# A change to a kernel

A Trainium2 kernel in raw Bass. Each change is traced through the code before it is run; then its result is given, and at the end why.

## The inputs

From the reference program:

~~~python
kernel_name = 'mk_gnn_resnorm_d4_gnn_r16_31a1ea'
~~~

The reference program's inputs, by name, type and shape:

~~~text
x: float32 [3125, 64]
src: int32 [103125]
dst: int32 [103125]
edge_attr_16: float32 [103125, 16]
edge_type_16: int32 [103125]
edge_type_4: int32 [103125]
edge_weight1: float32 [103125, 1]
L0_gnn_We: float32 [16, 64]
L0_gnn_be: float32 [64]
L0_gnn_W1: float32 [64, 64]
L0_gnn_b1: float32 [64]
L0_gnn_W2: float32 [64, 64]
L0_gnn_b2: float32 [64]
L1_gnn_We1: float32 [64, 128]
L1_gnn_as_e1: float32 [8, 16]
L1_gnn_ad_e1: float32 [8, 16]
L1_gnn_b_e1: float32 [128]
L1_gnn_bn1_g: float32 [128]
L1_gnn_bn1_b: float32 [128]
L1_gnn_We2: float32 [128, 256]
L1_gnn_as_e2: float32 [8, 32]
L1_gnn_ad_e2: float32 [8, 32]
L1_gnn_b_e2: float32 [32]
L1_gnn_Wd1: float32 [32, 128]
L1_gnn_as_d1: float32 [8, 16]
L1_gnn_ad_d1: float32 [8, 16]
L1_gnn_b_d1: float32 [128]
L1_gnn_bn2_g: float32 [128]
L1_gnn_bn2_b: float32 [128]
L1_gnn_Wd2: float32 [128, 512]
L1_gnn_as_d2: float32 [8, 64]
L1_gnn_ad_d2: float32 [8, 64]
L1_gnn_b_d2: float32 [64]
L2_gnn_W: float32 [4, 64, 64]
L2_gnn_b: float32 [4, 64]
L2_gnn_w_ih: float32 [192, 64]
L2_gnn_w_hh: float32 [192, 64]
L2_gnn_b_ih: float32 [192]
L2_gnn_b_hh: float32 [192]
L3_gnn_weight: float32 [16, 64, 64]
~~~

## The kernel

This version passes the check below. Parts that the changes do not touch are left out, as marked.

~~~python
from contextlib import ExitStack
import concourse.bass as bass
from concourse import mybir
ALU = mybir.AluOpType
ACT = mybir.ActivationFunctionType
AX = mybir.AxisListType.X
F32 = mybir.dt.float32
I32 = mybir.dt.int32
BF16 = mybir.dt.bfloat16
N, E, D = 3125, 103125, 64
NB = 25
NP = NB * 128
ACW = NP + 128
NS = 31
# ... lines 15 to 17 left out
SP, SL = 116, 896
K = 13
NG = NT // K
BIG = 1.0e30
# ... lines 22 to 24 left out
SW = 128 * NS
# ... lines 26 to 28 left out
SPL = 4064
class Sig:
    def __init__(self, sem, step=1):
        self.sem, self.step, self.sent, self.taken = sem, step, 0, 0
    def one(self):
        self.sent += self.step
        return self.sem, self.step
    def now(self):
        return self.sem, self.sent
    def next(self):
        self.taken += self.step
        return self.sem, self.taken
def build(nc, I, out):
    with ExitStack() as ctx:
        ctx.enter_context(nc.allow_non_contiguous_dma(reason="bias columns"))
        v, a, t, g, s = nc.vector, nc.scalar, nc.tensor, nc.gpsimd, nc.sync
        def sb(name, shape, dt=F32):
            return ctx.enter_context(nc.sbuf_tensor(name, shape, dt))
        def sig(name):
            return Sig(ctx.enter_context(nc.semaphore(name)))
        def dsig(name):
            return Sig(ctx.enter_context(nc.semaphore(name)), 16)
        def dram(name, shape, dt=F32):
            return nc.dram_tensor(name, shape, dt).ap()
        ps = [ctx.enter_context(nc.psum_tensor(f"ps{i}", [128, 512], F32)) for i in range(8)]
        V, A, T = sig("dve_done"), sig("act_done"), sig("pe_done")
        t2v, t2a, a2v = sig("pe_for_dve"), sig("pe_for_act"), sig("act_for_dve")
        const = sig("pool_consts")
        ident = sb("ident", [128, 128])
        iota = sb("iota", [128, 128])
        ones = sb("ones", [1, 128])
# ... lines 60 to 83 left out
        onec = sb("onec", [128, 1])
# ... lines 85 to 88 left out
        relS = small[:, 208:240]
# ... lines 90 to 100 left out
        edge_d = dram("edge_d", (128 * NTP, 8))
        cnt_d = dram("cnt_d", (NS << 21, 1), BF16)
        cnt4 = cnt_d.rearrange("(b p j c) o -> b p (j c o)", b=NS, p=128, c=128)
        key_d = dram("key_d", (SP, SL))
        flag_d = dram("flag_d", (4096, 2))
# ... lines 106 to 111 left out
        ctil = arena[:, 13234:13234 + NT].bitcast(I32)
        et4S = arena[0:SP, 14040:14040 + SL].bitcast(I32)
        krow = [ACC[:, ACW * (1 + j):ACW * (1 + j) + 2 * K * 128] for j in range(2)]
        zero = arena[:, 14950:15750].bitcast(BF16)
        types_in, key_out = dsig("types_in"), dsig("key_out")
        krow_in = [dsig("krow0_in"), dsig("krow1_in")]
        filled, flag0, flagged, counted = dsig("cnt_filled"), dsig("flag_zeroed"), dsig("flagged"), dsig("counted")
        counted_ready = sig("counts_ready")
# ... lines 120 to 126 stand in the diff
            for e in (v, a, t, g, s):
                for x in (V, A, T):
                    if x.sent:
                        e.wait_ge(*x.now())
                for x in (t2v, t2a, a2v):
                    if x.sent:
                        e.wait_ge(*x.now())
        def rv(x):
            return x[:, ::-1]
        HALVES = ((0, 403), (403, NT))
        def vector_scan(dst, src, back, init):
            v.wait_ge(*V.now())
            if back:
                v.tensor_tensor_scan(out=rv(dst), data0=rv(ne[:, :]), data1=rv(src), initial=init,
                                     op0=ALU.mult, op1=ALU.add).then_inc(*V.one())
            else:
                v.tensor_tensor_scan(out=dst, data0=ns[:, :], data1=src, initial=init,
                                     op0=ALU.mult, op1=ALU.add).then_inc(*V.one())
        def vector_carry(ends, back):
# ... lines 146 to 148 left out
            v.tensor_copy(cmp_, ends).then_inc(*V.one())
            mark["ends", back] = V.now()
            v.wait_ge(*t2v.next())
# ... lines 152 to 154 left out
            if back:
                v.tensor_tensor_scan(out=rv(cr[:, 0:SP - 1]), data0=rv(frow[0:1, 1, 1:SP]), data1=rv(er[:, 1:SP]),
                                     initial=0.0, op0=ALU.mult, op1=ALU.add).then_inc(*V.one())
            else:
                v.tensor_tensor_scan(out=cr[:, 1:SP], data0=frow[0:1, 0, 0:SP - 1], data1=er[:, 0:SP - 1],
                                     initial=0.0, op0=ALU.mult, op1=ALU.add).then_inc(*V.one())
            mark["carried", back] = V.now()
            v.wait_ge(*t2v.next())
            v.tensor_copy(res, ps[6][0:SP, 0:1]).then_inc(*V.one())
            return res
        def vector_prep():
            v.memset(ones[:, :], 1.0).then_inc(*V.one())
            v.memset(onec[:, :], 1.0).then_inc(*V.one())
            v.memset(ACC[:, 0:8 * SL], 0.0).then_inc(*V.one())
            v.memset(ACC[:, 8 * SL:8 * SL + 8 * NTP], -BIG).then_inc(*V.one())
# ... lines 170 to 175 left out
            v.tensor_tensor(out=ns[:, :], in0=dstS[:, 1:SL + 1], in1=dstS[:, 0:SL], op=ALU.is_equal).then_inc(*V.one())
            v.tensor_tensor(out=ne[:, :], in0=dstS[:, 1:SL + 1], in1=dstS[:, 2:SL + 2], op=ALU.is_equal).then_inc(*V.one())
# ... lines 178 to 181 left out
            v.wait_ge(*t2v.next())
            for i, (lo, hi) in enumerate(HALVES):
                v.tensor_tensor(out=rel[:, lo:hi], in0=dstT[:, lo:hi], in1=ps[i][:, 0:hi - lo],
                                op=ALU.subtract).then_inc(*V.one())
            v.tensor_reduce(out=cfl[:, 0:1], in_=ns[:, :], axis=AX, op=ALU.min).then_inc(*V.one())
            v.tensor_reduce(out=cfl[:, 1:2], in_=ne[:, :], axis=AX, op=ALU.min).then_inc(*V.one())
            v.wait_ge(*V.now())
            for k in range(2):
                v.tensor_copy(cb[:, 8 * k:8 * k + 8], cfl[:, k:k + 1].to_broadcast([SP, 8])).then_inc(*V.one())
            mark["cb"] = V.now()
            v.wait_ge(*t2v.next())
            v.tensor_copy(frow[:, 0:2, :].rearrange("h a p -> h (a p)"), ps[2][0:8, 0:2 * SP]).then_inc(*V.one())
            v.wait_ge(srcs_in.sem, 16)
            v.tensor_tensor(out=sf, in0=srcS, in1=dstS[:, 1:SL + 1], op=ALU.is_equal).then_inc(*V.one())
# ... lines 196 to 200 left out
            v.tensor_tensor(out=sa_, in0=sa_, in1=sb_, op=ALU.subtract).then_inc(*V.one())
# ... lines 202 to 206 left out
            v.reciprocal(sb_, sb_).then_inc(*V.one())
# ... lines 208 to 212 left out
            for c0, m in ((0, 4), (4, 3)):
                v.wait_ge(*t2v.next())
# ... lines 215 to 221 left out
        def vector_keys():
# ... lines 223 to 225 left out
            v.tensor_tensor(out=k3, in0=d3, in1=d3[:, :, 0:1].to_broadcast([SP, 7, 128]),
                            op=ALU.subtract).then_inc(*V.one())
# ... lines 228 to 282 left out
        def vector_segments(j):
# ... lines 284 to 288 left out
            v.tensor_tensor(out=flags, in0=dseg[b][:, 0:n, 1:129], in1=dseg[b][:, 0:n, 0:128],
                            op=ALU.is_equal).then_inc(*V.one())
            v.wait_ge(*V.now())
            v.tensor_scalar(flags, flags, -1.0, BIG, ALU.add, ALU.mult).then_inc(*V.one())
# ... lines 293 to 306 left out
        def sync_multiplicity(gi):
# ... lines 308 to 312 left out
            if gi % 2 == 0:
# ... lines 314 to 316 left out
                s.dma_start(krow[p % 2], row.partition_broadcast(128)).then_inc(*krow_in[p % 2].one())
                s.dma_start(cnt4[gi // 2][:, 0:2 * HALF * 128].rearrange("p (r c) -> p r c", r=8),
                            zero.unsqueeze(1).to_broadcast([128, 8, 1600])).then_inc(*filled.one())
        def tensor_prep():
            t.wait_ge(*const.now())
            t.wait_ge(*mark["brow"])
            for i, (lo, hi) in enumerate(HALVES):
                mm = t.matmul(ps[i][:, 0:hi - lo], ones[0:1, 0:128], brow[:, lo:hi], start=True, stop=True)
            mm.then_inc(*t2v.one())
            t.wait_ge(*mark["cb"])
            for k in range(2):
                mm = t.transpose(ps[2][0:8, SP * k:SP * (k + 1)], cb[:, 8 * k:8 * k + 8], ident[0:SP, 0:SP])
            mm.then_inc(*t2v.one())
            cmp_, cr = small[0:SP, 236:237], small[0:1, SP:2 * SP]
            for back in (False, True):
                t.wait_ge(*mark["ends", back])
# ... lines 333 to 336 left out
            for c0, m in ((0, 4), (4, 3)):
                for c in range(c0, c0 + m):
                    mm = t.transpose(ps[c0 // 4][:, SP * (c - c0):SP * (c - c0) + SP],
# ... lines 340 to 376 left out
        def vector_add_windows(gi, FA, o, added, banks):
            regs = vector_windows(gi)
            for c, (k0, m) in enumerate(CHUNKS):
                bk = (NC_ * gi + c) % banks
                v.wait_ge(o["mm"].sem, NC_ * gi + c + 1)
                for i in range(m):
# ... lines 383 to 386 left out
                    add = v.tensor_tensor(out=win, in0=win, in1=ps[bk][0:FA, 128 * i:128 * i + 128], op=ALU.add)
# ... lines 388 to 395 left out
                    g.wait_ge(o["mm"].sem, NC_ * (gi - nb + 1))
# ... lines 397 to 404 left out
                v.wait_ge(o["mm"].sem, NC_ * (gi - 1))
# ... lines 406 to 408 left out
        def tensor_products(gi, msg, oh, FA, o, added, banks):
            b = gi % 2
            for c, (k0, m) in enumerate(CHUNKS):
# ... lines 412 to 414 left out
                for i in range(m):
                    mm = t.matmul(ps[u % banks][0:FA, 128 * i:128 * i + 128], msg[:, k0 + i, :], oh[b][:, k0 + i, :],
# ... lines 417 to 461 left out
        def tensor_to_T():
            t.wait_ge(*mark["normed"])
            for j, b0 in enumerate(range(0, NB, 4)):
# ... lines 465 to 467 left out
                for b in range(b0, b0 + nb):
                    mm = t.transpose(ps[j % 4][0:D, 128 * (b - b0):128 * (b - b0) + 128], xn[:, b, :], ident[:, :])
                mm.then_inc(*t2v.one())
        def vector_add_transposed():
            for j, b0 in enumerate(range(0, NB, 8)):
                nb = min(8, NB - b0)
                v.wait_ge(*t2v.next())
# ... lines 475 to 477 left out
        def tensor_add_transposed(src):
            for j, b0 in enumerate(range(0, NB, 8)):
                nb = min(8, NB - b0)
                for b in range(b0, b0 + nb):
                    mm = t.transpose(ps[j % 4][:, D * (b - b0):D * (b - b0) + D], src[0:D, 128 * b:128 * b + 128],
                                     ident[0:D, 0:D])
                mm.then_inc(*t2v.one())
# ... lines 485 to 535 left out
        def scalar_l0():
            a.wait_ge(*mark["l0_ready"])
            for gi in range(NG):
                b, q = gi % 2, gi % GB0
                if gi >= 2:
                    a.wait_ge(o_l0["mm"].sem, NC_ * (gi - 1))
                a.wait_ge(*mark["l0_pre", gi])
                a.activation(mb[b][:, :, 0:64], gb0[q], ACT.Relu).then_inc(*o_l0["msg"].one())
        def tensor_l0():
            t.wait_ge(*w0.now())
            for gi in range(NG):
# ... lines 547 to 550 left out
                for k in range(K):
                    mm = t.matmul(ps[6 + k // 8][:, 64 * (k % 8):64 * (k % 8) + 64], ea[b][:, 128 * k:128 * k + 128],
                                  We, start=True, stop=True)
                mm.then_inc(*eam.one())
# ... lines 555 to 557 left out
        def sync_w0():
            s.dma_start(We[0:16, :], I["L0_gnn_We"][:, :]).then_inc(*w0.one())
            s.dma_start(We[16:17, :], I["L0_gnn_be"].unsqueeze(0)).then_inc(*w0.one())
            s.dma_start(W1, I["L0_gnn_W1"][:, :]).then_inc(*w0.one())
            s.dma_start(W2, I["L0_gnn_W2"][:, :]).then_inc(*w0.one())
            s.dma_start(b1, I["L0_gnn_b1"].unsqueeze(1)).then_inc(*w0.one())
            s.dma_start(b2, I["L0_gnn_b2"].partition_broadcast(128)).then_inc(*w0.one())
# ... lines 565 to 586 left out
        def sync_weights(kin, C, W_in, as_in, ad_in):
            HC = 8 * C
            s.dma_start(wl[0:kin, 0:HC], W_in[:, :]).then_inc(*gat_w.one())
            for o, x in ((512, as_in), (1024, ad_in)):
                s.dma_start(wl[:, o:o + HC], x.rearrange("h c -> (h c)").partition_broadcast(128)).then_inc(*gat_w.one())
        def vector_l0_end():
# ... lines 593 to 596 left out
            v.tensor_tensor(out=cum, in0=cum, in1=deg, op=ALU.subtract).then_inc(*V.one())
            mark["cum"] = V.now()
            v.wait_ge(*t2v.next())
# ... lines 600 to 610 left out
            v.tensor_scalar(fpair[:, :, 1], low[:, :], 0.0, None, ALU.is_equal).then_inc(*V.one())
# ... lines 612 to 614 left out
            for j, b0 in enumerate(range(0, NB, 8)):
                nb = min(8, NB - b0)
                v.wait_ge(*t2v.next())
# ... lines 618 to 621 left out
        def scalar_l0_end():
            for i, (c, w) in enumerate(CHP):
                a.wait_ge(*t2a.next())
                a.activation(xT[0:D, c:c + w], ps[i % 2][0:D, 0:w], ACT.Gelu, bias=b1).then_inc(*A.one())
                mark["gelu", i] = A.now()
        def tensor_l0_end():
# ... lines 628 to 633 left out
            for b in range(NB):
                mm = t.matmul(ps[7][:, b:b + 1], cum[:, 128 * b:128 * b + 128], one64, start=True, stop=True)
            mm.then_inc(*t2v.one())
            t.wait_ge(*mark["gelu", len(CHP) - 1])
            for j, b0 in enumerate(range(0, NB, 8)):
# ... lines 639 to 641 left out
                for b in range(b0, b0 + nb):
                    mm = t.matmul(ps[2 + j % 2][:, D * (b - b0):D * (b - b0) + D], xT[0:D, 128 * b:128 * b + 128], W2,
                                  start=True, stop=True)
                mm.then_inc(*t2v.one())
        EARLY, BESIDE, MERGED, LATE = 25, 48, NS, 24
        def scatter_counts(c0, c1):
            for c in range(c0, c1):
                g.indirect_dma_start(
                    out=cnt_d, out_offset=bass.IndirectOffsetOnAxis(ap=cidx[:, c:c + 1], axis=0),
                    in_=cval[:, c:c + 1], in_offset=None).then_inc(*counted.one())
        def gpsimd_flags():
            g.wait_ge(*flag0.now())
            g.wait_ge(*mark["fslot"])
            for b in range(NB):
                g.indirect_dma_start(
                    out=flag_d, out_offset=bass.IndirectOffsetOnAxis(ap=node[:, b:b + 1], axis=0),
# ... lines 658 to 667 left out
        sync_weights(64, 16, I[L + "We1"], I[L + "as_e1"], I[L + "ad_e1"])
        barrier()
        packed, eT, mxT = sig("gat_packed"), sig("gat_eT"), sig("gat_maxT")
        logit, prob, wready = sig("gat_logit"), sig("gat_prob"), sig("gat_weighted")
        tile_mm, tile_oh, tile_out = sig("gat_tile_mm"), sig("gat_tile_oh"), sig("gat_tile_out")
        lists_g = [dsig("gat_lists0"), dsig("gat_lists1")]
        gat_d, gat_sc, gat_b = (dsig(f"gat_{x}") for x in ("dd", "sc", "bias"))
# ... lines 675 to 681 stand in the diff
        A5 = ACC[:, :].rearrange("p (i n) -> p i n", i=5)
# ... lines 683 to 688 stand in the diff
            s.dma_start(frs, flag_d[0:SPL, 0:1].rearrange("s o -> o s")).then_inc(*flag_in.one())
            s.dma_start(grs, flag_d[0:SPL, 1:2].rearrange("s o -> o s")).then_inc(*flag_in.one())
# ... lines 691 to 701 stand in the diff
                v.tensor_tensor_scan(out=nrow, data0=onec[0:1, 0:1].to_broadcast([1, SPL]), data1=frs, initial=-1.0,
                                     op0=ALU.mult, op1=ALU.add).then_inc(*V.one())
            elif gi == 5:
                v.tensor_tensor(out=frs[:, 0:SPL - 1], in0=frs[:, 0:SPL - 1], in1=grs[:, 1:SPL],
                                op=ALU.add).then_inc(*V.one())
            elif gi == 7:
                v.wait_ge(*V.now())
# ... lines 709 to 731 stand in the diff
        def gat(name, kin, C, dst, following, bn):
            HC = 8 * C
            RW = HC + 8
            M, NPL, MX = PLANES[C]
            RS = M * NPL
            mxc = M * (NPL - 1) + MX
            nout = 128 if dst is None else C
# ... lines 739 to 743 left out
            ht = dram(name + "_h", (NP, RW))
            dtb = dram(name + "_d", (NP, 8))
# ... lines 746 to 753 left out
            ini_d = dram(name + "_ini", (896, 8))
            sdt_d = edge_d.rearrange("(e q) h -> e (q h)", e=128)
            layer = "abcd".index(name)
            p0, p1 = EARLY + (BESIDE + MERGED) * layer, NT - BESIDE - MERGED - LATE
            tm0, to0, tq0 = tile_mm.sent, tile_oh.sent, tile_out.sent
            pk0, et0, mx0, lg0, pb0, wr0 = (x.sent for x in (packed, eT, mxT, logit, prob, wready))
            sc_0, sd_0, tn0, to_0, hot0, smm0, sad0 = (
                x.sent for x in (scale_mm, scaled, turned, turn_out, slot_hot, slot_mm, slot_add))
# ... lines 762 to 782 left out
            def vector_table():
                v.wait_ge(*weights)
                v.wait_ge(*V.now())
                for k, vec in ((0, av), (1, dv)):
# ... lines 787 to 789 left out
                    v.tensor_reduce(out=wa[:, 8 * k:8 * k + 8], in_=pr.rearrange("p (h c) -> p h c", h=8),
                                    axis=AX, op=ALU.add).then_inc(*V.one())
                mark["wa"] = V.now()
                v.wait_ge(*t2v.next())
# ... lines 794 to 797 left out
                for i, (b0, n) in enumerate(chunks):
                    if i % 2:
                        v.wait_ge(*t2v.next())
# ... lines 801 to 803 left out
                v.memset(ACC[:, 0:NPL * SPL], 0.0).then_inc(*V.one())
# ... lines 805 to 808 left out
                v.wait_ge(*t2v.next())
# ... lines 810 to 812 left out
            def scalar_table():
                for i, (b0, n) in enumerate(chunks):
                    if i % 2 == 0:
                        a.wait_ge(*t2a.next())
# ... lines 817 to 820 left out
            def tensor_table():
                t.wait_ge(*weights)
                t.wait_ge(*mark["wa"])
                for b in range(NB):
                    mm = t.matmul(ps[4][:, 16 * b:16 * b + 16], xT[0:kin, 128 * b:128 * b + 128], wa,
                                  start=True, stop=True)
                mm.then_inc(*t2v.one())
                for i, (b0, n) in enumerate(chunks):
                    if i >= 7:
                        t.wait_ge(*mark["row_h", i - 7])
                    for b in range(b0, b0 + n):
                        mm = t.matmul(ps[BK[i % 7]][:, HC * (b - b0):HC * (b - b0 + 1)], xT[0:kin, 128 * b:128 * b + 128],
                                      w, start=True, stop=True)
                    mm.then_inc(*(t2v if i % 2 else t2a).one())
# ... lines 835 to 838 left out
                t.transpose(ps[4][:, 448:504], fw[0:56, :], ident[0:56, 0:56]).then_inc(*t2v.one())
# ... lines 840 to 854 left out
            RT = 32 if C == 64 else 48
# ... lines 856 to 881 left out
            def vector_edge_onehot(c, n):
                h, k = half_no[c], c % OHT
                if h >= OHT // 8:
                    v.wait_ge(tile_mm.sem, tm0 + set_of(c - OHT + 7))
                v.tensor_tensor(out=ohr[:, k:k + n, :], in0=count.unsqueeze(1).to_broadcast([128, n, 128]),
                                in1=rel[:, c:c + n].unsqueeze(2).to_broadcast([128, n, 128]),
                                op=ALU.is_equal).then_inc(*tile_oh.one())
# ... lines 889 to 894 left out
            def vector_edge_logits(gi):
# ... lines 896 to 913 left out
                v.tensor_tensor(out=e, in0=e, in1=ml[0:r, :], op=ALU.subtract).then_inc(*logit.one())
            def vector_edge_weights(gi):
# ... lines 916 to 919 left out
                v.tensor_tensor(out=wk, in0=pC[:, 0:8 * n].rearrange("p (k h) -> p k h", h=8),
                                in1=wsT[:, c:c + n].unsqueeze(2).to_broadcast([128, n, 8]), op=ALU.mult).then_inc(*V.one())
# ... lines 922 to 950 left out
            def scalar_exp(gi):
# ... lines 952 to 954 left out
                a.activation(e, e, ACT.Exp).then_inc(*prob.one())
# ... lines 956 to 962 left out
            def scalar_slots(tile, reg):
                last = tile % S == S - 1 or tile == NT - 1
                if tile % S == 0:
                    a.wait_ge(tile_mm.sem, tm0 + set_of(tile))
                    if tile:
                        a.wait_ge(tile_out.sem, tq0 + set_of(tile) - 1)
# ... lines 969 to 972 left out
                if C == 64:
                    a.activation(win[:, 0:4, bass.ds(reg, 128)], pl[0].rearrange("p (i c) -> p i c", c=128),
                                 ACT.Copy)
                    a.activation(win[:, 4, bass.ds(reg, 128)], pl[1], ACT.Copy).then_inc(*(tile_out if last else A).one())
                else:
                    a.activation(win[:, 0:NPL, bass.ds(reg, 128)], pl[0].rearrange("p (i c) -> p i c", c=128),
                                 ACT.Copy).then_inc(*(tile_out if last else A).one())
# ... lines 980 to 991 left out
            def tensor_turn_scores(gi):
# ... lines 993 to 996 left out
                t.transpose(eR[0:8 * n, :], sc[:, b, 0:8 * n], ident[:, :]).then_inc(*eT.one())
            def tensor_turn_back(gi):
# ... lines 999 to 1003 left out
                t.transpose(pC[:, 0:r], et[0:r, b, :], ident[0:r, 0:r]).then_inc(*mxT.one())
            def tensor_tile(tile):
# ... lines 1006 to 1008 left out
                if tile % S == 0 and tile >= R * S:
                    t.wait_ge(tile_out.sem, tq0 + set_of(tile) - R)
                pl, oh = planes(tile), ohr[:, tile % OHT, :]
                for i in range(NPL):
                    o = pl[i // 4][:, 128 * (i % 4):128 * (i % 4) + 128]
                    mm = t.matmul(o, gbr[:, tile % RT, M * i:M * i + M], oh, start=True, stop=True)
                if tile % S == S - 1 or tile == NT - 1:
                    mm.then_inc(*tile_mm.one())
# ... lines 1017 to 1029 left out
            def gpsimd_pass():
                g.wait_ge(*tab.now())
                for gi in range(NGR):
                    c0, n = GR[gi]
                    for c in range(c0, c0 + n):
                        if c >= RT and c % S == 0:
                            g.wait_ge(tile_mm.sem, tm0 + set_of(c - RT))
                        g.indirect_dma_start(
                            out=gbr[:, c % RT, 0:RW], out_offset=None, in_=ht,
                            in_offset=bass.IndirectOffsetOnAxis(ap=srcT[:, c:c + 1], axis=0)).then_inc(*gat_g[gi % 3].one())
                        if layer == 3:
                            scatter_counts(p0 + (p1 - p0) * c // NT, p0 + (p1 - p0) * (c + 1) // NT)
                g.wait_ge(*tile_out.now())
                s0 = p0 if layer < 3 else p1
                scatter_counts(s0, s0 + BESIDE)
            def gpsimd_merge():
                s0 = (p0 if layer < 3 else p1) + BESIDE
                for b in range(NS):
                    g.wait_ge(slot_mm.sem, smm0 + b + 1)
                    scatter_counts(s0 + b, s0 + b + 1)
                if layer == 3:
                    scatter_counts(s0 + NS, NT)
            def sync_pass():
                s.wait_ge(gat_sc.sem, sc0 + 16 * NB)
                s.wait_ge(*tab.now())
                if layer == 0:
                    for x in fseg_out:
                        s.wait_ge(*x.now())
                for gi in range(0, NGR, 2):
# ... lines 1059 to 1065 left out
                    if layer == 0:
                        sync_slot_rows(gi)
            vector_table()
            scalar_table()
            tensor_table()
            sync_table()
            gpsimd_table()
            vector_pass()
            scalar_pass()
# ... lines 1075 to 1138 stand in the diff
                        c, w_ = CHS[j]
                        for i in range(NPL):
                            v.wait_ge(scale_mm.sem, sc_0 + j * NPL + i + 1)
                            x = A5[0:M, NPL - 1 - i, c:c + w_]
                            v.tensor_tensor(out=x, in0=x, in1=ps[(j * NPL + i) % 3][0:M, 0:w_],
                                            op=ALU.mult).then_inc(*scaled.one())
                    for b in blocks(j - 1):
                        if b >= 2:
                            v.wait_ge(slot_mm.sem, smm0 + b - 1)
                        v.tensor_tensor(out=shot[b % 2], in0=iota[:, :], in1=relS[:, b:b + 1].to_broadcast([128, 128]),
                                        op=ALU.is_equal).then_inc(*slot_hot.one())
                        if b:
                            vector_slot_add(b - 1)
                vector_slot_add(NS - 1)
            held = {}
            def vector_slot_add(b):
                if b % 16 == 0:
                    n = min(16, NS - b)
# ... lines 1157 to 1162 left out
                win = nsum[0:nout, bass.ds(held["regs"][b % 16], 128)]
                v.tensor_tensor(out=win, in0=win, in1=ps[5 + b % 2][0:nout, 0:128], op=ALU.add).then_inc(*slot_add.one())
            def scalar_merge():
                for b in range(NS):
                    a.wait_ge(turned.sem, tn0 + b + 1)
                    if b >= 2:
                        a.wait_ge(slot_mm.sem, smm0 + b - 1)
                    a.activation(ybuf[b % 2][:, 0:nout], ps[3 + b % 2][:, 0:nout], ACT.Copy).then_inc(*turn_out.one())
            def tensor_node(b):
                t.wait_ge(turn_out.sem, to_0 + b + 1)
                t.wait_ge(slot_hot.sem, hot0 + b + 1)
                if b >= 2:
                    t.wait_ge(slot_add.sem, sad0 + b - 1)
# ... lines 1176 to 1184 stand in the diff
                        for i in range(NPL):
                            n, p = j * NPL + i, NPL - 1 - i
                            if n >= 3:
                                t.wait_ge(scaled.sem, sd_0 + n - 2)
                            t.matmul(ps[n % 3][0:M, 0:w_], hx[C][:, M * p:M * p + M], den[:, c:c + w_], start=True,
                                     stop=True).then_inc(*scale_mm.one())
                    for b in blocks(j - 1):
                        t.wait_ge(scaled.sem, sd_0 + NPL * j)
                        if b >= 2:
                            t.wait_ge(turn_out.sem, to_0 + b - 1)
                        for i in range(NPL):
                            mm = t.matmul(ps[3 + b % 2][:, 0:nout], A5[0:M, i, 128 * b:128 * b + 128],
                                          sel[C][0:M, nout * i:nout * i + nout], start=(i == 0), stop=(i == NPL - 1))
                        mm.then_inc(*turned.one())
                        if b:
                            tensor_node(b - 1)
                tensor_node(NS - 1)
            def vector_mean():
                if dst is not None:
                    v.wait_ge(gat_b.sem, b0_ + 16)
                    v.wait_ge(*slot_add.now())
                    v.tensor_scalar(dst[0][0:C, 0:NP], nsum[0:C, 0:NP], 0.125, small[0:C, 0:1], ALU.mult,
                                    ALU.add).then_inc(*V.one())
# ... lines 1208 to 1213 stand in the diff
            gpsimd_merge()
            vector_mean()
            for e in (v, a, t, g, s):
                e.wait_ge(*slot_add.now())
            barrier()
        def batchnorm():
            p = small[:, 0:8]
            part = small[:, 16:41]
            x = nsum[:, 0:N]
            o = xT[:, 0:N]
            def vector_bn():
                v.wait_ge(*bn_in.now())
                v.tensor_scalar(x, x, p[:, 0:1], None, ALU.add).then_inc(*V.one())
                v.wait_ge(*V.now())
                v.tensor_reduce(out=part, in_=x.rearrange("p (b n) -> p b n", b=25), axis=AX,
                                op=ALU.add).then_inc(*V.one())
                v.wait_ge(*V.now())
                v.tensor_reduce(out=p[:, 3:4], in_=part, axis=AX, op=ALU.add).then_inc(*V.one())
# ... lines 1232 to 1234 left out
                v.tensor_scalar(x, x, p[:, 3:4], None, ALU.subtract).then_inc(*V.one())
# ... lines 1236 to 1238 left out
                v.tensor_reduce(out=part, in_=o.rearrange("p (b n) -> p b n", b=25), axis=AX,
                                op=ALU.add).then_inc(*V.one())
                v.wait_ge(*V.now())
                v.tensor_reduce(out=p[:, 4:5], in_=part, axis=AX, op=ALU.add).then_inc(*V.one())
# ... lines 1243 to 1245 left out
                v.wait_ge(*a2v.next())
                v.reciprocal(p[:, 5:6], p[:, 5:6]).then_inc(*V.one())
# ... lines 1248 to 1251 left out
            def scalar_bn():
                a.wait_ge(*mark["bn_var"])
                a.activation(p[:, 5:6], p[:, 4:5], ACT.Sqrt).then_inc(*a2v.one())
# ... lines 1255 to 1286 left out
        NR = len(ring)
# ... lines 1288 to 1291 left out
        def sync_l2_prep():
            s.dma_start(wc[0:D, :], I["L2_W"][:, :]).then_inc(*w2.one())
            s.dma_start(wc[D:D + 1, :], I["L2_gnn_b"].rearrange("t e -> (t e)").unsqueeze(0)).then_inc(*w2.one())
# ... lines 1295 to 1314 left out
        def vector_block(b, width, per, base):
            hb, j = block_buffers(width), b % 4
            for i, c in enumerate(range(0, width, 512)):
                if (b + i) % 2:
                    v.wait_ge(*t2v.next())
# ... lines 1320 to 1324 left out
        def scalar_block(b, width, per, base):
            hb, j = block_buffers(width), b % 4
            for i, c in enumerate(range(0, width, 512)):
                if not (b + i) % 2:
                    a.wait_ge(*t2a.next())
# ... lines 1330 to 1334 left out
        def tensor_block(b, wts, kin, width, per):
            for i, c in enumerate(range(0, width, 512)):
# ... lines 1337 to 1340 left out
                t.matmul(ps[bank_of(b, i, per)][:, 0:w], xT[0:kin, 128 * b:128 * b + 128], wts[:, c:c + w], start=True,
                         stop=True).then_inc(*(t2v if (b + i) % 2 else t2a).one())
# ... lines 1343 to 1347 left out
        def vector_gate(i):
# ... lines 1349 to 1354 left out
            v.wait_ge(*a2v.next())
            v.wait_ge(*gate2v.next())
# ... lines 1357 to 1360 left out
            v.wait_ge(*a2v.next())
            v.tensor_tensor(out=h, in0=h, in1=n, op=ALU.subtract).then_inc(*V.one())
# ... lines 1363 to 1367 left out
        def scalar_gate(i):
# ... lines 1369 to 1372 left out
            a.wait_ge(*gate2a.next())
# ... lines 1374 to 1376 left out
            a.activation(z, prz[0:D, 256:256 + w], ACT.Sigmoid, bias=brz[:, 1:2]).then_inc(*a2v.one())
            a.wait_ge(*mark["rn", i])
            a.activation(n, r, ACT.Tanh, bias=bih[:, 2:3]).then_inc(*a2v.one())
        def tensor_gate(i, s0):
# ... lines 1381 to 1384 left out
            t.wait_ge(win_add.sem, s0 + min(2 * i + 1 + REACH, NS))
            if i >= 2:
                t.wait_ge(*mark["rn", i - 2])
            for q, o in ((0, prz[0:D, 0:w]), (1, prz[0:D, 256:256 + w])):
                t.matmul(o, wih[:, 64 * q:64 * q + 64], x, start=True, stop=False)
                mm = t.matmul(o, whh[:, 64 * q:64 * q + 64], h, start=False, stop=True)
            mm.then_inc(*gate2a.one())
# ... lines 1392 to 1486 left out
        def tensor_counts(stp):
            t.wait_ge(row_low.sem, NB * (stp + 1))
            for b in range(NS):
                if b >= 2:
                    t.wait_ge(y_sum.sem, NS * stp + b - 1)
                for h in range(2):
                    u = 2 * (NS * stp + b) + h
                    t.wait_ge(cnt_in[u % NR].sem, 16 * (u // NR + 1))
                    for i in range(HALF):
                        j = HALF * h + i
                        mm = t.matmul(ps[b % 2][:, 0:192], ring[u % NR][:, i, :],
# ... lines 1498 to 1511 left out
        def vector_counts(stp):
            v.memset(acc[0:D, :], 0.0).then_inc(*V.one())
            v.wait_ge(*V.now())
            for b in range(NS + 1):
                if b < NS:
# ... lines 1517 to 1521 left out
                    v.tensor_reduce(out=ysum[b % 2], in_=ps[b % 2][:, 0:192].rearrange("p (k f) -> p f k", k=3),
                                    axis=AX, op=ALU.add).then_inc(*y_sum.one())
# ... lines 1524 to 1666 left out
~~~

## The check

Each version is built for the chip and then run in the instruction-level simulator with its race detector on. The run must end, and the outputs must be finite and agree with the reference within bounds. A version can fail by a data race, a semaphore race, a deadlock, NaN or inf, wrong values, a read of memory that it has not written, or a refusal by the build. The simulator fills memory that was never written with NaN and refuses most reads of bytes that still belong to an earlier tile.

## Change 1, to the kernel above

~~~diff
--- before.py
+++ after.py
@@ -120,7 +120,7 @@
         lists, srcs_in, next_in = dsig("lists_in"), dsig("srcS_in"), dsig("next_in")
         srcT_in = dsig("srcT_in")
         seg_d = dram("seg_d", (NGR, 128, 129))
-        slot_d = dram("slot_d", (3, 4096))
+        slot_d = dram("slot_d", (1, 4352))
         zeroed = dsig("edge_d_zeroed")
         mark = {}
         def barrier():
@@ -675,7 +675,7 @@
         ini_in, ini_out, ini_back = dsig("gat_ini_in"), dsig("gat_ini_out"), dsig("gat_ini_back")
         tab = dsig("gat_table")
         gat_g = [dsig(f"gat_rows{j}") for j in range(3)]
-        slots_in, bn_in = dsig("gat_slots_in"), dsig("bn_in")
+        bn_in = dsig("bn_in")
         flag_in, slot_out = dsig("flag_in"), dsig("slot_out")
         scale_mm, scaled, turned, turn_out = sig("gat_scale_mm"), sig("gat_scaled"), sig("gat_turned"), sig("gat_turn_out")
         slot_hot, slot_mm, slot_add = sig("gat_slot_hot"), sig("gat_slot_mm"), sig("gat_slot_add")
@@ -683,6 +683,12 @@
         CHS = [(c, min(512, SW - c)) for c in range(0, SW, 512)]
         nsum = pool[:, 16300:16300 + ACW]
         frs, grs, nrow = (ACC[0:1, SPL * j:SPL * (j + 1)] for j in (2, 3, 4))
+        QS, CS = 16, SW // 16
+        neg = pool[:, 22045:22045 + CS + 1]
+        first_s, row_d = pool[:, 13000:13000 + NS], dram("row_d", (1, SPL))
+        neg_in, rel_in = dsig("neg_in"), dsig("rel_in")
+        part_in, share_out = dsig("slot_parts_in"), dsig("shares_out")
+        ends_mm, carry_mm, carried = sig("slot_ends"), sig("slot_carries_mm"), sig("slot_carries")
         def sync_slot_map():
             s.wait_ge(flagged.sem, 16 * NB)
             s.wait_ge(*zeroed.now())
@@ -691,11 +697,17 @@
         def sync_slot_rows(gi):
             if gi == 10:
                 s.wait_ge(*mark["slot_first"])
-                s.dma_start(slot_d[2:3, 0:SPL - 1], frs[:, 1:SPL]).then_inc(*slot_out.one())
-                s.dma_start(slot_d[1:2, 0:SPL], grs).then_inc(*slot_out.one())
+                s.dma_start(slot_d[0:1, 0:SPL], grs).then_inc(*slot_out.one())
+                s.dma_start(row_d, nrow).then_inc(*slot_out.one())
             elif gi == 18:
-                s.wait_ge(*mark["slot_cont"])
-                s.dma_start(slot_d[0:1, 0:SPL], frs).then_inc(*slot_out.one())
+                s.wait_ge(*slot_out.now())
+                s.dma_start(relS[:, 0:NS], row_d[0, 0:SW].rearrange("(b p) -> p b", p=128)).then_inc(*rel_in.one())
+                firsts = row_d[0, 0:SW].rearrange("(b c) -> b c", c=128)[:, 0]
+                s.dma_start(first_s, firsts.partition_broadcast(128)).then_inc(*rel_in.one())
+                by_seg = slot_d[0, 0:SW].rearrange("(q c) -> q c", q=QS).unsqueeze(0).to_broadcast([8, QS, CS])
+                s.dma_start(neg[:, 0:CS], by_seg).then_inc(*neg_in.one())
+                ends = slot_d[0, CS:CS + SW].rearrange("(q c) -> q c", q=QS)[:, 0:1].unsqueeze(0).to_broadcast([8, QS, 1])
+                s.dma_start(neg[:, CS:CS + 1], ends).then_inc(*neg_in.one())
         def vector_slot_map(gi):
             if gi == 3:
                 v.wait_ge(flag_in.sem, 32)
@@ -709,23 +721,9 @@
                 v.tensor_copy(winS[:, 0:NS], nrow[:, 0:SW].rearrange("o (b c) -> o b c", c=128)[:, :, 0]).then_inc(*V.one())
                 v.tensor_scalar(grs, frs, -BIG, None, ALU.mult).then_inc(*V.one())
                 mark["slot_first"] = V.now()
-            elif gi == 14:
-                v.wait_ge(slot_out.sem, 32)
-                v.tensor_scalar(frs, frs, -1.0, 1.0, ALU.mult, ALU.add).then_inc(*V.one())
-                mark["slot_cont"] = V.now()
-        def vector_slot_nodes():
-            v.wait_ge(*t2v.next())
-            v.tensor_copy(relS[:, 0:NS], ps[7][:, 0:NS]).then_inc(*V.one())
-            v.wait_ge(*V.now())
-            v.tensor_tensor(out=relS[:, 0:NS], in0=relS[:, 0:NS], in1=ps[6][:, 0:NS], op=ALU.subtract).then_inc(*V.one())
-            v.wait_ge(*V.now())
-        def tensor_slot_nodes():
-            t.wait_ge(*tile_out.now())
-            for b in range(NS):
-                t.matmul(ps[7][:, b:b + 1], nrow[:, 128 * b:128 * b + 128], onec[0:1, 0:1], start=True, stop=True)
-            mm = t.matmul(ps[6][:, 0:NS], ones[0:1, 0:128], nrow[:, 0:SW].rearrange("o (b c) -> o b c", c=128)[:, :, 0],
-                          start=True, stop=True)
-            mm.then_inc(*t2v.one())
+            elif gi == 24:
+                v.wait_ge(rel_in.sem, 32)
+                v.tensor_tensor(out=relS[:, 0:NS], in0=relS[:, 0:NS], in1=first_s, op=ALU.subtract).then_inc(*V.one())
         PLANES = {16: (72, 2, 64), 32: (100, 3, 64), 64: (106, 5, 96)}
         BK = (0, 1, 2, 3, 5, 6, 7)
         STORES = ((0, 8), (8, 8), (16, 8), (24, 1))
@@ -1075,64 +1073,107 @@
             tensor_pass()
             sync_pass()
             gpsimd_pass()
-            Z = [pool[:, 4064 * j:4064 * (j + 1)] for j in range(4)]
             ybuf = [pool[:, 19700 + 128 * j:19828 + 128 * j] for j in range(2)]
             shot = [pool[:, 19956 + 128 * j:20084 + 128 * j] for j in range(2)]
-            negS, conS, lastS = Z[0][MX:MX + 8, 0:SW + 1], Z[0][0:8, 0:SW + 1], Z[3][0:8, 0:SW]
             m_, den = A5[MX:MX + 8, NPL - 1, 0:SW], A5[0:8, 0, 0:SW]
-            si0 = slots_in.sent
+            xm, xw, fl, fr, fac = (pool[:, 256 * j:256 * j + CS] for j in range(5))
+            con = pool[:, 1280:1280 + CS + 1]
+            cin, whole = pool[:, 1536:1538], pool[:, 1540:1544]
+            wrow = pool[0:1, 1600:2112].rearrange("o (k p) -> o k p", k=4)
+            crow = pool[0:1, 2112:2112 + 258].rearrange("o (k p) -> o k p", k=2)
+            ps0, em0, cm0, cr0, sh0 = part_in.sent, ends_mm.sent, carry_mm.sent, carried.sent, share_out.sent
+            def segments(x):
+                return x.rearrange("h (q c) -> h q c", q=QS)
             def sync_slots():
-                s.wait_ge(*tile_mm.now())
+                s.wait_ge(*tile_out.now())
                 s.wait_ge(*wready.now())
-                s.wait_ge(*slot_out.now())
-                for j, o in ((1, negS), (0, conS), (2, lastS)):
-                    s.dma_start(o, slot_d[j, 0:o.shape[1]].partition_broadcast(8)).then_inc(*slots_in.one())
+                s.dma_start(xm, segments(m_)).then_inc(*part_in.one())
+                s.dma_start(xw, segments(den)).then_inc(*part_in.one())
                 if dst is not None:
                     s.dma_start(small[0:C, 0:1], dst[1].unsqueeze(1)).then_inc(*gat_b.one())
                 else:
                     for j, x in enumerate(bn):
                         s.dma_start(small[:, j:j + 1], x.unsqueeze(1)).then_inc(*bn_in.one())
                 s.wait_ge(*mark["shares"])
+                s.dma_start(segments(den), xw).then_inc(*share_out.one())
                 if following is not None:
                     sync_weights(*following)
+            def vector_wholes():
+                v.memset(nsum[:, :], 0.0).then_inc(*V.one())
+                v.tensor_scalar(con, neg, 0.0, None, ALU.is_equal).then_inc(*V.one())
+                v.tensor_reduce(out=whole[:, 0:1], in_=neg[:, 0:CS], axis=AX, op=ALU.add).then_inc(*V.one())
+                v.tensor_reduce(out=whole[:, 1:2], in_=neg[:, 1:CS + 1], axis=AX, op=ALU.add).then_inc(*V.one())
+                v.wait_ge(*V.now())
+                v.tensor_scalar(whole[:, 2:4], whole[:, 0:2], 0.0, None, ALU.is_equal).then_inc(*V.one())
+                mark["wholes"] = V.now()
+                v.memset(crow[:, 0, 0:1], 0.0).then_inc(*V.one())
+                v.memset(crow[:, 1, 128:129], 0.0).then_inc(*V.one())
+                v.wait_ge(*t2v.next())
+                v.tensor_copy(wrow, ps[7][0:1, 0:512].rearrange("o (k p) -> o k p", k=4)).then_inc(*V.one())
+            def vector_scans(x, steps, op0, op1, left, right):
+                v.tensor_tensor_scan(out=fl, data0=steps[:, 0:CS], data1=x, initial=left, op0=op0,
+                                     op1=op1).then_inc(*V.one())
+                v.tensor_tensor_scan(out=rv(fr), data0=rv(steps[:, 1:CS + 1]), data1=rv(x), initial=right, op0=op0,
+                                     op1=op1).then_inc(*V.one())
+            def vector_node(k, x, steps, op0, op1, start):
+                vector_scans(x, steps, op0, op1, start, start)
+                mark["ends", k] = V.now()
+                v.wait_ge(ends_mm.sem, em0 + k + 1)
+                v.tensor_tensor_scan(out=crow[:, 0, 1:129], data0=wrow[:, 2 * k, :], data1=ps[5][0:1, 0:128], initial=start,
+                                     op0=op0, op1=op1).then_inc(*V.one())
+                v.tensor_tensor_scan(out=rv(crow[:, 1, 0:128]), data0=rv(wrow[:, 2 * k + 1, :]),
+                                     data1=rv(ps[5][0:1, 128:256]), initial=start, op0=op0, op1=op1).then_inc(*carried.one())
+                v.wait_ge(carry_mm.sem, cm0 + k + 1)
+                v.tensor_copy(cin, ps[6][:, 0:2]).then_inc(*V.one())
+                v.wait_ge(*V.now())
+                vector_scans(x, steps, op0, op1, cin[:, 0:1], cin[:, 1:2])
+                v.wait_ge(*V.now())
             def vector_slots():
-                top, tops, wgt, tot = Z[1][MX:MX + 8, 0:SW], Z[2][MX:MX + 8, 0:SW], Z[1][0:8, 0:SW], Z[2][0:8, 0:SW]
+                v.wait_ge(*tile_mm.now())
                 v.wait_ge(*tile_out.now())
-                v.wait_ge(slots_in.sem, si0 + 48)
-                v.memset(nsum[:, :], 0.0).then_inc(*V.one())
-                v.tensor_tensor_scan(out=top, data0=negS[:, 0:SW], data1=m_, initial=-BIG, op0=ALU.add,
-                                     op1=ALU.max).then_inc(*V.one())
-                v.wait_ge(*V.now())
-                v.tensor_tensor_scan(out=rv(tops), data0=rv(negS[:, 1:SW + 1]), data1=rv(top), initial=-BIG, op0=ALU.add,
-                                     op1=ALU.max).then_inc(*V.one())
-                v.wait_ge(*V.now())
-                v.tensor_tensor(out=m_, in0=m_, in1=tops, op=ALU.subtract).then_inc(*V.one())
+                if layer == 0:
+                    v.wait_ge(*neg_in.now())
+                vector_wholes()
+                v.wait_ge(part_in.sem, ps0 + 32)
+                v.wait_ge(*V.now())
+                vector_node(0, xm, neg, ALU.add, ALU.max, -BIG)
+                v.tensor_tensor(out=fl, in0=fl, in1=fr, op=ALU.max).then_inc(*V.one())
+                v.wait_ge(*V.now())
+                v.tensor_tensor(out=xm, in0=xm, in1=fl, op=ALU.subtract).then_inc(*V.one())
                 mark["slot_x"] = V.now()
                 v.wait_ge(*a2v.next())
-                v.tensor_tensor(out=den, in0=den, in1=wgt, op=ALU.mult).then_inc(*V.one())
-                v.wait_ge(*V.now())
-                v.tensor_tensor_scan(out=tot, data0=conS[:, 0:SW], data1=den, initial=0.0, op0=ALU.mult,
-                                     op1=ALU.add).then_inc(*V.one())
-                v.wait_ge(*V.now())
-                v.tensor_tensor(out=tot, in0=tot, in1=lastS, op=ALU.mult).then_inc(*V.one())
-                v.wait_ge(*V.now())
-                v.tensor_tensor_scan(out=rv(den), data0=rv(conS[:, 1:SW + 1]), data1=rv(tot), initial=0.0, op0=ALU.mult,
-                                     op1=ALU.add).then_inc(*V.one())
-                v.wait_ge(*V.now())
-                v.tensor_scalar(den, den, 1e-16, None, ALU.add).then_inc(*V.one())
-                v.wait_ge(*V.now())
-                v.reciprocal(den, den).then_inc(*V.one())
-                v.wait_ge(*V.now())
-                v.tensor_tensor(out=den, in0=den, in1=wgt, op=ALU.mult).then_inc(*V.one())
+                v.tensor_tensor(out=xw, in0=xw, in1=fac, op=ALU.mult).then_inc(*V.one())
+                v.wait_ge(*V.now())
+                vector_node(1, xw, con, ALU.mult, ALU.add, 0.0)
+                v.tensor_tensor(out=fl, in0=fl, in1=fr, op=ALU.add).then_inc(*V.one())
+                v.wait_ge(*V.now())
+                v.tensor_tensor(out=fl, in0=fl, in1=xw, op=ALU.subtract).then_inc(*V.one())
+                v.wait_ge(*V.now())
+                v.tensor_scalar(fl, fl, 1e-16, None, ALU.add).then_inc(*V.one())
+                v.wait_ge(*V.now())
+                v.reciprocal(fl, fl).then_inc(*V.one())
+                v.wait_ge(*V.now())
+                v.tensor_tensor(out=xw, in0=fl, in1=fac, op=ALU.mult).then_inc(*V.one())
                 mark["shares"] = V.now()
             def scalar_shares():
                 a.wait_ge(*mark["slot_x"])
-                a.activation(Z[1][0:8, 0:SW], m_, ACT.Exp).then_inc(*a2v.one())
+                a.activation(fac, xm, ACT.Exp).then_inc(*a2v.one())
+            def tensor_slots():
+                t.wait_ge(*tile_out.now())
+                t.wait_ge(*mark["wholes"])
+                for k in range(4):
+                    mm = t.transpose(ps[7][0:1, 128 * k:128 * k + 128], whole[:, k:k + 1], ident[:, :])
+                mm.then_inc(*t2v.one())
+                for k in range(2):
+                    t.wait_ge(*mark["ends", k])
+                    t.transpose(ps[5][0:1, 0:128], fl[:, CS - 1:CS], ident[:, :])
+                    t.transpose(ps[5][0:1, 128:256], fr[:, 0:1], ident[:, :]).then_inc(*ends_mm.one())
+                    t.wait_ge(carried.sem, cr0 + k + 1)
+                    t.transpose(ps[6][:, 0:1], crow[:, 0, 0:128], ident[0:1, 0:1])
+                    t.transpose(ps[6][:, 1:2], crow[:, 1, 1:129], ident[0:1, 0:1]).then_inc(*carry_mm.one())
             def blocks(j):
                 return range(4 * j, min(4 * j + 4, NS)) if 0 <= j < len(CHS) else ()
             def vector_merge():
-                if layer == 0:
-                    vector_slot_nodes()
                 v.wait_ge(*V.now())
                 for j in range(len(CHS) + 1):
                     if j < len(CHS):
@@ -1176,9 +1217,7 @@
                 t.matmul(ps[5 + b % 2][0:nout, 0:128], ybuf[b % 2][:, 0:nout], shot[b % 2], start=True,
                          stop=True).then_inc(*slot_mm.one())
             def tensor_merge_slots():
-                if layer == 0:
-                    tensor_slot_nodes()
-                t.wait_ge(*mark["shares"])
+                t.wait_ge(share_out.sem, sh0 + 16)
                 for j in range(len(CHS) + 1):
                     if j < len(CHS):
                         c, w_ = CHS[j]
@@ -1208,6 +1247,7 @@
             vector_slots()
             sync_slots()
             scalar_shares()
+            tensor_slots()
             vector_merge()
             scalar_merge()
             tensor_merge_slots()
~~~

### Trace

1. Hunks in order.
 - `slot_d` shrinks from (3, 4096) to (1, 4352).
 - `slots_in` goes. `neg_in`, `rel_in`, `part_in`, `share_out`, `ends_mm`, `carry_mm`, `carried` arrive, with `neg` (pool 22045:22294), `first_s` (13000:13031) and `row_d`.
 - `sync_slot_rows` at gi 10 stores `grs` and `nrow`. At gi 18 it loads `relS`, `first_s` and `neg`.
 - `vector_slot_map` loses gi 14 and gains gi 24. The two slot_nodes functions go.
 - The `Z` scans on 8 partitions become scans on 128 partitions (8 heads x 16 segments of CS = 248), in pool 0:2370. Banks 5, 6, 7 carry transposes.
 - The merge now waits on `share_out`, and `tensor_slots()` is called.

2. DRAM bounds. SW = 3968. `by_seg` reads slots 0..3967. `ends` slices 248:4216, inside 4352, and picks 248(q+1), so 248, 496, ..., 3968. The store writes 0..4063, so index 3968 is written. `row_d` is written 0..4063 and read 0..3967. Sync waits `slot_out.now()`, which is 32 for two DMAs, so both loads follow complete stores.

3. Who finishes `nrow` and `grs` before gi 10? `mark["slot_first"] = V.now()` follows the `grs` write and the `winS` copy of `nrow`, and sync waits for it. ACC columns for j = 2, 3, 4 lie outside the two planes of layer 0 (NPL = 2, ACC 0:8128). The layer 1 memset reaches plane 2, after the stores ended.

4. Is gi 24 reached? `eR[0:8 * n, :]` limits n to 16, so with NT = 806 (13 x 62, matching HALVES' 403) there are at least 51 groups. Vector waits `rel_in.sem, 32`, both loads; sync issued them at gi 18, needing gi 7 of vector by the printed waits. No cycle. The call line of `vector_slot_map` is left out; 3, 5, 7 and 14 were all reached before.

5. Is `relS` the same value? Load: `relS[p,b] = nrow[128b+p]`. `first_s[p,b] = nrow[128b]`. Their difference equals the old `ps[7] - ps[6]`. `vector_merge` begins with `v.wait_ge(*V.now())`, so the hot rows read finished data.

6. Partition p = 16h + q. `neg[p,c]` is slot 248q + c and `neg[p,248]` is the next segment's first slot. `xm` from `segments(m_)` has the same order: [8,16,248] against [128,248], equal counts, with the tile's own partitions in dim 0 on each side. Whether the builder wants identical shapes is not printed; the Trainium skill does not say.

7. Local and carried scans. Left: state = step + state, max x, with `steps[:, 0:CS]`. The carry across a segment needs the sum of `neg[:,0:248]`, which is `whole[:,0]`; right needs `neg[:,1:249]`, `whole[:,1]`. For node 1 the product of `con` is 1 only if that sum is 0: `whole[:, 2:4]`. Transposes k = 0..3 put these in `wrow` rows 0..3, and `wrow[:, 2 * k]` picks 0 then 2. `crow[0,p+1]` is the left state after p, read as 0:128; `crow[1,p]` is the right state, read as 1:129. p = 0 and p = 127 take the memset zeros.

8. Is zero a legal start for the max, where the old code gave -BIG? It meets `neg[0,0]`. The node scan starts at -1, so slot 0 is flagged, and 0 - BIG removes it. The same flag stops head h-1 from flowing into head h at p = 16h.

9. Right carry between heads: p = 15 receives from p = 16 through `neg[15,248]`, slot 3968. If unflagged, the sum of head 0 would absorb head 1's node 0. The scatter covers `for b in range(NB)`, so 3200 nodes, 75 of them padding. With slot = node + start // 128, padding starts at 103125 // 128 = 805, giving slots from 3930 to about 4005, which contain 3968. SPL = 4064 fits this reading. The line that fills `fpair[:, :, 0]` is left out, so this holds by inference only.

10. Magnitudes. Sums of `neg` reach at most about 250 x 1e30, and the scan over 128 `wrow` values at most about 4e34, below fp32's limit. The sum `fl + fr - xw` counts the own slot once. All terms are non-negative, so the reciprocal sees at least about 1e-16. Share = fac / total, as before.

11. Raw `m_` now stays in rows MX:MX+8 where the difference stood. The merge multiplies these rows by the scale. Unhit slots hold 0 from the one-hot product or the memset, so even a 1e16 share gives a finite number. How `sel` treats these rows is left out; old values there were nonzero too.

12. PSUM. `tensor_slots` waits `tile_out.now()` (ScalarE done with planes) and `mark["wholes"]` (vector past the pass). Bank 7 is read after `t2v.next()`. Bank 5, k = 1 waits `mark["ends", 1]`, after the vector's k = 0 carry scans. Bank 6, k = 1 waits `carried` cr0 + 2, after the `cin` copy. The merge's banks 0..6 open after `share_out`, itself after `mark["shares"]`. VectorE has one PSUM tensor input per carry scan.

13. Can the tensor read `crow[0]` before its scan is done, since only the second scan increments `carried`? The Trainium skill's PSUM page calls the VectorE queue strict FIFO, and the second scan starts behind the first. `scalar_slots` uses the same form on its engine. The memsets of `crow` are covered by the `V.now()` wait before `vector_node(0)`. Little risk remains.

14. Vector read-after-write: `wrow` is waited; `fl`, `fr` are followed by `v.wait_ge(*V.now())`; `cin` is waited before use as `initial`, as is each later in-place step. `fac` is ordered by `a2v.next()`. The second scans overwrite `fl`, `fr` after `ends_mm` and `carry_mm`, so the tensor's reads ended.

15. `mark["ends", k]`: keys 0 and 1 equal False and True of the prep. `tensor_prep` reads its own marks at its build, before any `gat`; `tensor_slots` comes after `vector_slots`. The t2v pair in wholes is balanced, and the removed slot_nodes pair goes together.

16. Pool reuse. Vector waits `tile_mm.now()` and `tile_out.now()` before writing con, whole or `nsum`. Sync fills xm and xw after `tile_out.now()`, and the last `tile_out` follows the last `tile_mm`. The C = 64 ring (32 x 530 = 16960) would end below `neg`. `neg` must survive four layers; other users of 22045:22294 are left out.

17. `sync_weights` now runs while the `share_out` DMA may still read `xw` at pool 256:504. Does `wl` lie there? Its declaration is left out, so nothing printed makes it a race.

18. The den write-back: the share DMA starts after `mark["shares"]`, and `xw`'s own load had been waited. The tensor waits sh0 + 16, and the vector writes A5 only after `scale_mm`, which follows that. Ordered.

19. Weighing: no printed line gives a certain fault. Doubts are the hidden placement of `wl`, the left-out users of the pool ranges of `neg` and `first_s`, and the shape forms of the DMAs. The riskiest new access is the merge's read of `den`, closed by `t.wait_ge(share_out.sem, sh0 + 16)`. A pass is expected; a data race in the pool would be the next guess.

Verdict before the run: it passes the check (chance of passing: 75 in 100).

### Result

The version passed the check. It also gave the right result on a Trainium2 chip.

## Why change 1 passed

A near version failed with a data race:

~~~text
PsumBankConflict: PSUM bank conflict (core 0): PE WRITE(ps6) and the earlier DVE READ(ps6) both use PSUM bank 6, partitions 0-31, and nothing orders them: the earlier instruction is DVE instruction #2676 and engine PE is only synchronized with DVE instructions through #2675.
Prior Instruction I-30050 : DVE TensorCopy wait:S[slot_carries_mm]>=2 out=[dt.float32@pool_set+1536:[[23516, 128], [1, 2]]] in=[dt.float32@ps6_set:[[512, 128], [1, 2]]]  update:S[dve_done]++1
[cut]
~~~

From that version to this one (the hunks that bear on the fault; 3 others are left out):

~~~diff
--- before.py
+++ after.py
@@ -717,17 +722,7 @@
                 v.tensor_scalar(grs, frs, -BIG, None, ALU.mult).then_inc(*V.one())
                 mark["slot_first"] = V.now()
-        def vector_slot_nodes():
-            v.wait_ge(*t2v.next())
-            v.tensor_copy(relS[:, 0:NS], ps[7][:, 0:NS]).then_inc(*V.one())
-            v.wait_ge(*V.now())
-            v.tensor_tensor(out=relS[:, 0:NS], in0=relS[:, 0:NS], in1=ps[6][:, 0:NS], op=ALU.subtract).then_inc(*V.one())
-            v.wait_ge(*V.now())
-        def tensor_slot_nodes():
-            t.wait_ge(*tile_out.now())
-            for b in range(NS):
-                t.matmul(ps[7][:, b:b + 1], nrow[:, 128 * b:128 * b + 128], onec[0:1, 0:1], start=True, stop=True)
-            mm = t.matmul(ps[6][:, 0:NS], ones[0:1, 0:128], nrow[:, 0:SW].rearrange("o (b c) -> o b c", c=128)[:, :, 0],
-                          start=True, stop=True)
-            mm.then_inc(*t2v.one())
+            elif gi == 24:
+                v.wait_ge(rel_in.sem, 32)
+                v.tensor_tensor(out=relS[:, 0:NS], in0=relS[:, 0:NS], in1=first_s, op=ALU.subtract).then_inc(*V.one())
         PLANES = {16: (72, 2, 64), 32: (100, 3, 64), 64: (106, 5, 96)}
         BK = (0, 1, 2, 3, 5, 6, 7)
@@ -1225,6 +1218,4 @@
                          stop=True).then_inc(*slot_mm.one())
             def tensor_merge_slots():
-                if layer == 0:
-                    tensor_slot_nodes()
                 t.wait_ge(share_out.sem, sh0 + 16)
                 for j in range(len(CHS) + 1):
~~~

The place most easily broken is bank 6 after the second carry round. VectorE reads it in `v.tensor_copy(cin, ps[6][:, 0:2])`, and nothing in `tensor_slots` waits for the k = 1 copy. The next TensorE write to bank 6 must therefore be held elsewhere. Here it lies in the merge, behind `t.wait_ge(share_out.sem, sh0 + 16)`. Sync issues that DMA only after `mark["shares"]`, which counts VectorE work later than the copy.

In the near version `tensor_merge_slots` first called `tensor_slot_nodes` in layer 0. Its only wait was `tile_out.now()`, long met, and its matmul wrote `ps[6][:, 0:NS]` before the share wait. The message names that pair: the `ps6` copy that waited `slot_carries_mm` >= 2, DVE #2676, against a PE write synchronized only through #2675, likely the right carry scan that `carried` signals. This version removes that matmul and its reader and forms `relS` in SBUF at gi 24.

The rule is the PSUM page's: two engines on one bank and quadrant need ordering, whatever the address. On a chip it raises `PSUM_COLLISION` when accesses overlap; the near version's chip run is not run. Within the rounds, the k = 1 transposes into bank 6 wait for the second increment of `carried`, which follows the k = 0 copy.

The trace in hindsight. Step 12 decided it: the merge's banks open only after `share_out`, "itself after `mark["shares"]`". It covers bank 6 without singling out the removed matmul as the hazard. Recounted: 3968 / 16 = 248, ends slice 248:4216, node 3125 + 805 = 3930, 32 x 530 = 16960. Steps 4, 9, 11, 16 and 17 rested on left-out lines or inference: the calls per group, the `fpair` flags, `sel`, the pool layout and `wl`. The pass settles the DMA shape doubt of step 6, and shows no race in the pool and no wrong value from slot 3968 in these runs.

To carry over. When new TensorE and VectorE exchanges through a PSUM bank are placed before existing work, find the next TensorE write to each bank and check that it waits for the last VectorE read, including writes done only in the first layer.
